# A change to a kernel

A Trainium2 kernel in raw Bass. Each change is traced through the code before it is run; then its result is given, and at the end why.

## The inputs

From the reference program:

~~~python
kernel_name = 'mk_adj_resnorm_d4_adj_r2_62e921'
~~~

The reference program's inputs, by name, type and shape:

~~~text
x: float32 [64, 128, 128]
adj: float32 [64, 128, 128]
L0_gnn_Wq: float32 [128, 128]
L0_gnn_Wk: float32 [128, 128]
L0_gnn_Wv: float32 [128, 128]
L1_gnn_W_l: float32 [128, 128]
L1_gnn_W_r: float32 [128, 128]
L1_gnn_w_attn: float32 [16]
L2_gnn_W1: float32 [256, 128]
L2_gnn_b1: float32 [128]
L2_gnn_W2: float32 [128, 128]
L2_gnn_b2: float32 [128]
L2_gnn_gamma: float32 [128]
L2_gnn_beta: float32 [128]
L3_gnn_weight: float32 [128, 128]
L3_gnn_bias: float32 [128]
~~~

## The kernel

This version passes the check below. Parts that the changes do not touch are left out, as marked.

~~~python
from contextlib import ExitStack
import concourse.bass as bass
from concourse import mybir
F32 = mybir.dt.float32
ALU = mybir.AluOpType
ACT = mybir.ActivationFunctionType
AX = mybir.AxisListType
P = 128
B = 64
HEADS = 8
HF = P // HEADS
SLOPE = 0.2
# ... lines 13 to 19 left out
TILES = 10
ECAP = TILES * P
CHUNK = 512
CHUNKS = -(-ECAP // CHUNK)
Q = 4
# ... lines 25 to 31 left out
class Steps:
    def __init__(self, eng, sem, base=0):
        self.eng, self.sem, self.base, self.n = eng, sem, base, 0
    def add(self, instruction):
        instruction.then_inc(self.sem, 1)
        self.n += 1
    def wait(self):
        self.eng.wait_ge(self.sem, self.base + self.n)
# ... lines 40 to 44 left out
    for pos in range(4):
        step(0, pos, False)
    with eng.Fori(1, NG // 4 - 1) as K:
        for pos in range(4):
# ... lines 49 to 56 left out
def layer0(nc, e):
    c = ExitStack()
    with c:
        def sb(name, shape, dt=F32):
            return c.enter_context(nc.sbuf_tensor("a_" + name, shape, dt))
        def sem(name):
            return c.enter_context(nc.semaphore("a_" + name))
        cur, ident = e.cur, e.ident
        xin, ain, x_in = e.xin, e.ain, e.x_in
        xT = sb("xT", [P, 2, G, P])
# ... lines 67 to 77 left out
        res = sb("res", [P, G, P])
        mean = sb("mean", [P, G])
        junk = sb("junk", [P, 2, P])
        xT_mm, xT_ok, t_mm, t_ok, xv_mm, xv_ok, s_mm = (sem(k) for k in (
            "xT_mm", "xT_ok", "t_mm", "t_ok", "xv_mm", "xv_ok", "s_mm"))
        top_ok, ex_ok, pr_ok, prT_mm, prT_ok, o_mm, cen_ok, sq_ok = (sem(k) for k in (
            "top_ok", "ex_ok", "pr_ok", "prT_mm", "prT_ok", "o_mm", "cen_ok", "sq_ok"))
        res_ok, seq_f, seq_b = sem("res_ok"), sem("seq_f"), sem("seq_b")
        bX, bT, bV, bS, bP, bO = e.banks[:6]
        with nc.Block() as block:
# ... lines 88 to 94 left out
            def _(pe):
                def step(K, pos, inner):
# ... lines 97 to 138 left out
            def _(act):
                def step(K, pos, inner):
                    n = 4 * K + pos
                    f, h = n + 2, n + 1
                    if group(f, inner):
                        act.wait_ge(xT_mm, f + 1)
                        if inner or f >= 2:
                            act.wait_ge(s_mm, f - 1)
                        act.copy(xT[:, pos % 2, :, :], grp(bX)).then_inc(xT_ok, 1)
                    if group(n, inner):
                        act.wait_ge(prT_mm, n + 1)
                        act.copy(prT[:, pos % 2, :, :], grp(bP)).then_inc(prT_ok, 1)
                    if group(h, inner):
                        b = (pos + 1) % 2
                        act.wait_ge(top_ok, h + 1)
                        if inner or h >= 2:
                            act.wait_ge(pr_ok, h - 1)
                        for g in range(G):
                            act.activation(ex[:, b, g, :], sm[:, b, g, :], ACT.Exp, bias=top[:, b, g:g + 1],
                                           accum_out=den[:, b, g:g + 1]).then_inc(ex_ok, 1)
                    if group(f, inner):
                        act.wait_ge(t_mm, f + 1)
                        act.copy(tT[:, pos % 2, :, :], grp(bT)).then_inc(t_ok, 1)
                        act.wait_ge(xv_mm, f + 1)
                        if inner or f >= 4:
                            act.wait_ge(o_mm, f - 3)
                        act.copy(xv[:, (pos + 2) % 4, :, :], grp(bV)).then_inc(xv_ok, 1)
                    if group(n - 1, inner):
                        act.wait_ge(cen_ok, n)
                        for g in range(G):
                            if inner or G * (n - 1) + g >= 2:
                                act.wait_ge(sq_ok, G * (n - 1) + g - 1)
                            act.activation(junk[:, g % 2, :], cur[:, (n - 1) * G + g, :], ACT.Square,
                                           accum_out=e.sqsum[:, bass.ds((n - 1) * G + g, 1)]).then_inc(sq_ok, 1)
                every_group(act, step, 1)
            @block.vector
            def _(v):
                def step(K, pos, inner):
# ... lines 177 to 220 left out
def prepare(nc, e):
    c = ExitStack()
    with c:
        def sem(name):
            return c.enter_context(nc.semaphore("p_" + name))
# ... lines 226 to 229 left out
        bank = e.banks[0]
# ... lines 231 to 260 left out
def packed_buffers(nc, c, tag, slots, row_slots):
    s = Packed()
    def sb(name, shape, dt=F32):
        return c.enter_context(nc.sbuf_tensor(tag + name, shape, dt))
    def sem(name):
        return c.enter_context(nc.semaphore(tag + name))
# ... lines 267 to 270 left out
    s.after = sb("after", [P, ECAP], BF16)
    s.SI = sb("SI", [P, 4, ECAP], F32R)
    s.SIb = sb("SIb", [P, ECAP], BF16)
    s.SJ = sb("SJ", [P, slots, ECAP], F32R)
    s.SIT = sb("SIT", [P, row_slots, TILES, P])
    s.xin = sb("xin", [P, 2, P])
    s.xT = sb("xT", [P, P])
    s.hi = sb("hi", [P, 2 * P], F32R)
    s.lo = sb("lo", [P, 2 * P], F32R)
    s.junk = sb("junk", [P, P])
    s.mean = sb("mean", [P, Q])
    s.res = sb("res", [P, Q, P])
# ... lines 283 to 293 left out
    s.xT_mm = sem("xT_mm")
    s.xT_ok = sem("xT_ok")
    s.p_mm = sem("p_mm")
    s.hi_ok = sem("hi_ok")
    s.lo_ok = sem("lo_ok")
    s.u_mm = sem("u_mm")
# ... lines 300 to 304 left out
def width(k):
    return chunk(k).stop - chunk(k).start
def tiles(k):
    return range(4 * k, min(4 * k + 4, TILES))
def every_step(eng, step, extra):
    step(0, -1, False)
    for pos in range(8):
        step(0, pos, False)
    with eng.Fori(1, B // 8 - 1) as K:
        for pos in range(8):
            step(K, pos, True)
    for n in range(B - 8, B + extra):
        step(n // 8, n % 8, False)
# ... lines 318 to 377 left out
def gather_pairs(pe, s, bank, pos, k):
    w, cs, r = width(k), chunk(k), pos % 4
# ... lines 380 to 383 left out
def residual(v, e, s, z, i):
    part = e.cur[:, bass.ds(Q * i, Q), :]
# ... lines 386 to 402 left out
def layer1_packed(nc, e):
    c = ExitStack()
    with c:
        def sb(name, shape, dt=F32):
            return c.enter_context(nc.sbuf_tensor("b_" + name, shape, dt))
        def sem(name):
            return c.enter_context(nc.semaphore("b_" + name))
# ... lines 410 to 431 left out
        z_ok = sem("z_ok")
# ... lines 433 to 438 left out
        o_mm = sem("o_mm")
        os_ok = sem("os_ok")
        seq_c = sem("seq_c")
        ring = e.banks[0:3]
        bU = e.banks[3:5]
# ... lines 444 to 446 left out
        def summed(n, inner):
            return inner or LAG <= n < B + LAG
# ... lines 449 to 458 left out
        def batches(K, pos):
            return 8 // Q * K + pos // Q
# ... lines 461 to 464 left out
        def pair_bank(pos, k):
            return bU[(pos + k) % 2]
        with nc.Block() as block:
            @block.sync
            def _(sp):
                def step(K, pos, inner):
                    n = 8 * K + pos
                    if inner or 0 <= n < B:
                        if inner or n >= 2:
                            sp.wait_ge(s.c_ok, n - 1)
                        sp.dma_start(s.ain[:, pos % 2, :], e.adj_v[:, n, :]).then_inc(s.a_in[pos % 2], 16)
                    m, b = n - 2, pos % 2
                    if inner or 0 <= m < B:
                        if inner or m >= 2:
                            sp.wait_ge(si_out[b], 16 * (4 * K + (pos - 2) // 2))
                        sp.wait_ge(s.si_ok, n - 1)
                        sp.dma_start(e.si_v[:, m, :], s.SI[:, (pos - 2) % 4, :].bitcast(F32)).then_inc(si_out[b], 16)
                    m, b, r = n - 3, (pos - 3) % 2, (pos - 3) % 8
                    if inner or 0 <= m < B:
                        if inner or m >= 2:
                            sp.wait_ge(sj_out[b], 16 * (4 * K + (pos - 3) // 2))
                            sp.wait_ge(sit_out[b], 16 * (4 * K + (pos - 3) // 2))
                        sp.wait_ge(s.sj_ok, 3 * n - 6)
                        sp.dma_start(e.sj_v[:, m, :], s.SJ[:, r, :].bitcast(F32)).then_inc(sj_out[b], 16)
                        sp.wait_ge(s.sit_ok, 3 * n - 6)
                        sp.dma_start(e.sit_v[:, m, :].rearrange("p (j i) -> p j i", i=P),
                                     s.SIT[:, r, :, :]).then_inc(sit_out[b], 16)
# ... lines 492 to 502 left out
            def _(pe):
# ... lines 504 to 508 left out
                def step(K, pos, inner):
# ... lines 510 to 527 left out
                    if transposed(n, pos, inner):
                        pe.wait_ge(ex_ok, batches(K, pos))
# ... lines 530 to 540 left out
                    if S:
# ... lines 542 to 544 left out
                        for k in range(CHUNKS):
                            if k == 2 and transposed(n, pos, inner):
                                pe.wait_ge(at_ok, batches(K, pos))
# ... lines 548 to 551 left out
                    if A:
                        if pos % Q == 0 and (inner or n > 0):
                            pe.wait_ge(es_ok, batches(K, pos))
                        score(0)
                    if N:
# ... lines 557 to 559 left out
                        pe.transpose(pair_bank(pos, 1)[:, 0:P], s.xin[:, (pos + 1) % 2, :], e.ident[:, :]).then_inc(s.xT_mm, 1)
                    if A:
                        gather(2)
                    if N:
                        pe.wait_ge(s.c_ok, g + 1)
                        pe.wait_ge(s.si_ok, g + 1)
                        for k in range(CHUNKS):
                            if S:
                                pe.wait_ge(w_ok, 3 * m + k + 1)
                            elif k == 2 and transposed(n, pos, inner):
                                pe.wait_ge(at_ok, batches(K, pos))
# ... lines 571 to 573 left out
                    if N:
                        pe.wait_ge(s.xT_ok, g + 1)
                        pe.matmul(pair_bank(pos, 1)[:, 0:2 * P], s.xT[:, :], e.WlrT[:, :, :], start=True, stop=True).then_inc(s.p_mm, 1)
                    if A:
                        score(2)
                    if S:
# ... lines 580 to 586 left out
                        d.then_inc(o_mm, 1)
# ... lines 588 to 598 left out
            def _(act):
                normalise_x(act, e, s, 0, 0, False)
                start_rows(act, e, s, 0, 0, False)
                def step(K, pos, inner):
# ... lines 603 to 607 left out
                    def slope(k):
                        act.wait_ge(s.u_mm, 3 * n + k + 1)
                        if inner or 3 * n + k >= 2:
                            act.wait_ge(e_mm, 3 * n + k - 1)
                        act.mul(vv[:, (pos + k) % 2, 0:width(k)], pair_bank(pos, k)[:, 0:width(k)], SLOPE).then_inc(t_ok, 1)
                    if A:
                        slope(0)
                    if transposed(n, pos, inner):
                        act.wait_ge(at_mm, i)
                        act.copy(aT[:, (pos // Q + 1) % 2, :, :],
                                 ring[2][:, 0:TILES * H].rearrange("p (j c) -> p j c", c=H)).then_inc(at_ok, 1)
                    if A:
                        slope(1)
                    if maximised(n, pos, inner):
                        act.wait_ge(e_mm, 3 * n)
                        if inner or n > Q:
                            act.wait_ge(z_ok, i - 1)
                        act.copy(es[:, :], bE[0:2 * H, 0:ECAP]).then_inc(es_ok, 1)
                    if S:
                        q = (pos - LAG) % Q
                        act.wait_ge(at_ok, softmaxes(K, pos))
                        if inner or m >= 2:
                            act.wait_ge(o_mm, m - 1)
                        act.copy(wt[:, (pos - LAG) % 2, :, P:W],
                                 aT[:, parity(pos), :, HEADS * q:HEADS * (q + 1)]).then_inc(wa_ok, 1)
                    if N:
                        shorten_rows(act, s, K, pos + 1, inner or g >= 1)
                        act.wait_ge(s.xT_mm, g + 1)
                        act.copy(s.xT[:, :], pair_bank(pos, 1)[:, 0:P]).then_inc(s.xT_ok, 1)
# ... lines 637 to 640 left out
                    if N:
                        act.wait_ge(s.p_mm, g + 1)
                        if inner or g >= 1:
                            act.wait_ge(s.u_mm, 3 * g)
                        act.copy(s.hi[:, :], pair_bank(pos, 1)[:, 0:2 * P]).then_inc(s.hi_ok, 1)
                        if inner or g >= 8:
                            act.wait_ge(g_mm, 3 * g - 21)
                        act.copy(grs[:, (pos + 1) % 8, :], pair_bank(pos, 1)[:, P:2 * P]).then_inc(s.hi_ok, 1)
                    if N2:
                        normalise_x(act, e, s, K, pos + 2, inner or n >= 0)
                    if softened(n, pos, inner):
                        act.wait_ge(z_ok, i)
# ... lines 653 to 655 left out
                    if S:
                        act.wait_ge(o_mm, m + 1)
                        if (pos - LAG) % Q == 0 and (inner or m >= 2 * Q):
                            act.wait_ge(s.cen_ok, i - 2)
                        act.copy(os[:, parity(pos), (pos - LAG) % Q, :], ring[0][:, 0:W]).then_inc(os_ok, 1)
                    if N:
                        if inner or g >= 8:
                            act.wait_ge(o_mm, g - 7)
# ... lines 664 to 668 left out
            def _(v):
                number_rows(v, e, s, 0, 0, False)
                select_rows(v, e, s, 0, 0, False)
                def step(K, pos, inner):
# ... lines 673 to 677 left out
                    def bend(k):
                        v.wait_ge(t_ok, 3 * n + k + 1)
                        w, b = width(k), (pos + k) % 2
                        v.tensor_tensor(vv[:, b, 0:w], bU[b][:, 0:w], vv[:, b, 0:w], ALU.max).then_inc(v_ok, 1)
# ... lines 682 to 689 left out
                    if S:
                        v.wait_ge(at_ok, softmaxes(K, pos))
                        if inner or m >= 2:
                            v.wait_ge(o_mm, m - 1)
                        for k in range(CHUNKS):
# ... lines 695 to 697 left out
                            v.tensor_tensor(wt[:, b, 4 * k:4 * k + r, 0:P].rearrange("p r (h f) -> p r h f", h=HEADS),
                                            ring[k][:, 0:P * r].rearrange("p (r h f) -> p r h f", r=r, h=HEADS),
                                            att.unsqueeze(3).broadcast_to([P, r, HEADS, HF]), ALU.mult).then_inc(w_ok, 1)
                    if finished(n, pos, inner):
                        part = os[:, (pos // Q) % 2, :, :]
                        f = Steps(v, seq_c, 7 * (i - 2))
                        v.wait_ge(os_ok, n - LAG)
                        f.add(v.reciprocal(rden[:, :, :], part[:, :, P:W]))
                        f.wait()
                        f.add(v.tensor_tensor(s.res[:, :, :].rearrange("p q (h f) -> p q h f", h=HEADS),
                                              part[:, :, 0:P].rearrange("p q (h f) -> p q h f", h=HEADS),
                                              rden[:, :, :].unsqueeze(3).broadcast_to([P, Q, HEADS, HF]), ALU.mult))
                        f.wait()
                        f.add(v.scalar_tensor_tensor(s.res[:, :, :], s.res[:, :, :], SLOPE, s.res[:, :, :], ALU.mult, ALU.max))
                    if centred(n, pos, inner):
                        f = Steps(v, seq_c, 7 * (i - 2))
# ... lines 714 to 717 left out
                    if softened(n, pos, inner):
                        z.wait()
                        v.tensor_tensor(top[:, :], es[0:H, :], top[:, :], ALU.subtract).then_inc(z_ok, 1)
                    if maximised(n, pos, inner):
                        v.wait_ge(es_ok, i)
                        v.wait_ge(pad_ok, 2)
                        z.add(v.tensor_tensor(mark[:, 1:ECAP], es[H:2 * H, 1:ECAP], es[H:2 * H, 0:ECAP - 1], ALU.subtract))
# ... lines 725 to 731 left out
                    if N:
# ... lines 733 to 736 left out
                        split_low(v, s, pair_bank(pos, 1), K, pos + 1, inner or g >= 1, 2)
# ... lines 738 to 745 left out
                every_step(v, step, LAG + 3)
def layer2_packed(nc, e):
    c = ExitStack()
    with c:
        def sb(name, shape, dt=F32):
            return c.enter_context(nc.sbuf_tensor("c_" + name, shape, dt))
        def sem(name):
            return c.enter_context(nc.semaphore("c_" + name))
# ... lines 754 to 760 stand in the diff
        lo = sb("lo", [P, 2, 2 * P], F32R)
        s.junk = sb("junk", [P, P])
        s.mean = sb("mean", [P, Q])
        s.res = sb("res", [P, Q, P])
        h = sb("h", [P, CHUNKS, CHUNK])
# ... lines 766 to 771 stand in the diff
        sit_in = [sem(f"sit_in{b}") for b in range(4)]
        s.x_ok = sem("x_ok")
        s.xT_mm = sem("xT_mm")
        xT_ok = sem("xT_ok")
        p_mm = sem("p_mm")
        hi_ok = sem("hi_ok")
        lo_ok = sem("lo_ok")
        s.u_mm = sem("u_mm")
        s.cen_ok = sem("cen_ok")
        s.sq_ok = sem("sq_ok")
        h_ok = sem("h_ok")
        y_mm = sem("y_mm")
        ysq_ok = sem("ysq_ok")
        sum_ok = sem("sum_ok")
# ... lines 786 to 798 stand in the diff
            return inner or 1 <= n <= B
        def part(n, pos, inner, k):
            return pos % Q == k % Q and (inner or Q + k <= n <= B + k)
        def batches(K, pos):
            return 8 // Q * K + pos // Q
        def rounds(K, pos):
            return 16 * (2 * K + pos // 4 + 1)
        with nc.Block() as block:
            @block.sync
            def _(sp):
                def step(K, pos, inner):
                    n = 8 * K + pos
                    if inner or 0 <= n < B:
                        if inner or n >= 4:
                            sp.wait_ge(s.u_mm, 3 * n - 9)
                        sp.dma_start(s.SJ[:, pos % 4, :].bitcast(F32), e.sj_v[:, n, :]).then_inc(sj_in[pos % 4], 16)
                        sp.dma_start(s.SI[:, pos % 4, :].bitcast(F32), e.si_v[:, n, :]).then_inc(si_in[pos % 4], 16)
                    m = n - 1
# ... lines 817 to 828 stand in the diff
                    n = 8 * K + pos
                    g = n + 1
                    A, N, S = gathered(n, inner), gathered(n + 1, inner), summed(n, inner)
                    def gather(k):
                        w, cs, r, b = width(k), chunk(k), pos % 4, pos % 2
                        if inner or n >= 1:
                            pe.wait_ge(h_ok, 3 * n + k - 2)
                        pe.matmul(bU[k][:, 0:w], hi[:, b, 0:P], s.SJ[:, r, cs], start=True, stop=False)
                        pe.matmul(bU[k][:, 0:w], lo[:, b, 0:P], s.SJ[:, r, cs], start=False, stop=False)
                        pe.matmul(bU[k][:, 0:w], hi[:, b, P:2 * P], s.SI[:, r, cs], start=False, stop=False)
                        pe.matmul(bU[k][:, 0:w], lo[:, b, P:2 * P], s.SI[:, r, cs], start=False, stop=True).then_inc(s.u_mm, 1)
                    def mlp(k):
                        pe.wait_ge(h_ok, 3 * n + k + 1)
                        if inner or n >= 1:
                            pe.wait_ge(z_ok, 3 * n + k - 2)
                        last = tiles(k).stop - 1
                        pe.matmul(bY[k][:, 0:width(k)], e.ones3[:, :], e.b2x[:, 0:width(k)], start=True, stop=False)
                        for j in tiles(k):
                            a = P * (j - 4 * k)
                            d = pe.matmul(bY[k][:, a:a + P], h[:, k, a:a + P], e.W2c[:, :], start=False, stop=(j == last))
# ... lines 849 to 851 left out
                        pe.wait_ge(sj_in[pos % 4], rounds(K, pos))
                        pe.wait_ge(si_in[pos % 4], rounds(K, pos))
                        gather(0)
                        gather(1)
                    if N:
# ... lines 857 to 863 stand in the diff
                        mlp(1)
                    if N:
# ... lines 866 to 880 stand in the diff
                        mlp(2)
                every_step(pe, step, 7)
            @block.scalar
            def _(act):
                normalise_x(act, e, s, 0, 0, False)
                def step(K, pos, inner):
                    n = 8 * K + pos
                    g = n + 1
                    A, N, N2 = gathered(n, inner), gathered(n + 1, inner), gathered(n + 2, inner)
                    def rectify(k):
                        act.wait_ge(s.u_mm, 3 * n + k + 1)
                        if inner or n >= 1:
                            act.wait_ge(y_mm, 3 * n + k - 2)
                        act.activation(h[:, k, 0:width(k)], bU[k][:, 0:width(k)], ACT.Relu,
                                       bias=e.b1c[:, 0:1]).then_inc(h_ok, 1)
                    def square(k):
                        act.wait_ge(y_mm, 3 * n + k + 1)
                        if inner or n >= 1:
                            act.wait_ge(sum_ok, 3 * n + k - 2)
                        act.activation(ysq[:, k, 0:width(k)], bY[k][:, 0:width(k)], ACT.Square).then_inc(ysq_ok, 1)
                    def root(k):
# ... lines 902 to 915 stand in the diff
                        root(0)
                        square(1)
                    if N:
# ... lines 919 to 927 stand in the diff
                        squares(act, e, s, batches(K, pos) - 2, range(Q // 2, Q))
                    if N2:
                        normalise_x(act, e, s, K, pos + 2, inner or n >= 0)
# ... lines 931 to 936 stand in the diff
                def step(K, pos, inner):
                    n = 8 * K + pos
                    g = n + 1
                    A, N, N2 = gathered(n, inner), gathered(n + 1, inner), gathered(n + 2, inner)
                    def total(k):
                        r = len(tiles(k))
                        v.wait_ge(ysq_ok, 3 * n + k + 1)
                        if inner or n >= 1:
                            v.wait_ge(z_ok, 3 * n + k - 2)
                        v.tensor_reduce(var[:, k, 0:r], ysq[:, k, 0:width(k)].rearrange("p (j f) -> p j f", f=P),
                                        AX.X, ALU.add).then_inc(sum_ok, 1)
                    def scale(k):
                        r = len(tiles(k))
                        v.wait_ge(root_ok, 3 * n + k + 1)
                        v.reciprocal(var[:, k, 0:r], var[:, k, 0:r]).then_inc(inv_ok, 1)
                        v.wait_ge(inv_ok, 3 * n + k + 1)
# ... lines 953 to 983 stand in the diff
                        total(1)
                    if N:
# ... lines 986 to 992 stand in the diff
                    if part(n, pos, inner, 1):
                        q.add(v.tensor_tensor(bb[:, :, :], e.bet[:, :].unsqueeze(1).broadcast_to([P, Q, P]),
                                              e.deg[:, 0, bass.ds(Q * i, Q)].unsqueeze(2).broadcast_to([P, Q, P]), ALU.mult))
                    if part(n, pos, inner, 2):
                        q.add(v.tensor_tensor(own(), own(), e.rstd[:, bass.ds(Q * i, Q)].unsqueeze(2).broadcast_to([P, Q, P]),
                                              ALU.mult))
                    if part(n, pos, inner, 3):
                        q.wait()
                        q.add(v.tensor_reduce(s.mean[:, :], s.res[:, :, :], AX.X, ALU.add))
                    if part(n, pos, inner, 4):
                        q.wait()
                        v.tensor_tensor(own(), s.res[:, :, :], s.mean[:, :].unsqueeze(2).broadcast_to([P, Q, P]),
                                        ALU.subtract).then_inc(s.cen_ok, 1)
# ... lines 1006 to 1008 left out
                every_step(v, step, 7)
class Masks:
    pass
def dense_masks(nc, c, e):
    m = Masks()
    def sb(name, shape):
        return c.enter_context(nc.sbuf_tensor("m_" + name, shape, F32))
# ... lines 1016 to 1023 left out
    banks = e.banks
    with nc.Block() as block:
# ... lines 1026 to 1039 left out
        def _(pe):
            pe.transpose(banks[1][0:HEADS, 0:P], e.hsel[:, :], e.ident[:, :]).then_inc(heads_mm, 1)
            pe.wait_ge(made, 2)
            pe.matmul(banks[2][:, 0:P], rep8[:, :], hselT[:, :], start=True, stop=True).then_inc(diag_mm, 1)
        @block.vector
        def _(v):
            v.wait_ge(masks, 3)
            v.tensor_scalar(m.Wpad[:, P - HEADS:P], e.hsel[:, :], e.wcol[:, 0:1], None, ALU.mult)
            v.tensor_copy(rep8[:, :].rearrange("k (r h) -> k r h", h=HEADS),
                          e.ident[0:HEADS, 0:HEADS].unsqueeze(1).broadcast_to([HEADS, RT, HEADS])).then_inc(made, 1)
            v.wait_ge(heads_mm, 1)
            v.tensor_copy(hselT[:, :], banks[1][0:HEADS, 0:P]).then_inc(made, 1)
            v.wait_ge(diag_mm, 1)
            v.tensor_copy(m.diag[:, :], banks[2][:, 0:P]).then_inc(diag_ok, 1)
            v.wait_ge(diag_ok, 1)
    return m
def layer1_dense(nc, e):
    c = ExitStack()
    with c:
        def sb(name, shape, dt=F32):
            return c.enter_context(nc.sbuf_tensor("gb_" + name, shape, dt))
        def sem(name):
            return c.enter_context(nc.semaphore("gb_" + name))
        cur, ident = e.cur, e.ident
        ain = sb("ain", [P, P])
        xin = sb("xin", [P, P])
        xT = sb("xT", [P, P])
# ... lines 1067 to 1078 left out
        res = sb("res", [P, P])
        mean = sb("mean", [P, 1])
        junk = sb("junk", [P, P])
        (a_in, x_ok, xT_mm, xT_ok, g_mm, gT_ok, lk_ok, lk_used, e_mm, rep_mm, arep_ok, top_ok, ex_ok, a_ok, aT_mm, aT_ok,
         o_mm, od_ok, out_mm, cen_ok, sq_ok, seq_g, seq_s, seq_t) = (sem(k) for k in (
# ... lines 1084 to 1086 left out
        bX, bG, bE, bR, bT, bO, bZ = e.banks[:7]
        masks = dense_masks(nc, c, e)
        NS = P // RS
        with nc.Block() as block:
# ... lines 1091 to 1097 left out
            def _(pe):
                with pe.Fori(0, B) as n:
                    pe.wait_ge(x_ok, n + 1)
                    pe.transpose(bX[:, 0:P], xin[:, :], ident[:, :]).then_inc(xT_mm, 1)
                    pe.wait_ge(xT_ok, n + 1)
                    pe.matmul(bG[:, 0:P], e.WlrT[:, 0, :], xT[:, :], start=True, stop=True)
                    pe.matmul(bG[:, P:2 * P], e.WlrT[:, 1, :], xT[:, :], start=True, stop=True)
                    pe.matmul(bG[:, 2 * P:3 * P], xT[:, :], e.WlrT[:, 1, :], start=True, stop=True).then_inc(g_mm, 1)
                    pe.wait_ge(a_in, 16 * n + 16)
                    pe.wait_ge(gT_ok, n + 1)
                    for t in range(NRT):
# ... lines 1109 to 1120 left out
                        pe.transpose(bT[:, 0:P], ex[:, :], ident[:, :]).then_inc(aT_mm, 1)
                        pe.wait_ge(aT_ok, m + 1)
                        pe.matmul(bO[:, 0:P], aT[:, :], gr[:, :], start=True, stop=True).then_inc(o_mm, 1)
# ... lines 1124 to 1126 left out
            def _(act):
                with act.Fori(0, B) as n:
                    act.wait_ge(xT_mm, n + 1)
                    act.copy(xT[:, :], bX[:, 0:P]).then_inc(xT_ok, 1)
                    act.wait_ge(g_mm, n + 1)
                    act.copy(gT[:, :, :], bG[:, 0:2 * P].rearrange("p (a f) -> p a f", a=2)).then_inc(gT_ok, 1)
                    act.copy(gr[:, :], bG[:, 2 * P:3 * P]).then_inc(seq_g, 1)
                    act.wait_ge(seq_g, n + 1)
                    for t in range(NRT):
# ... lines 1136 to 1139 left out
                        act.copy(aT[:, :], bT[:, 0:P]).then_inc(aT_ok, 1)
# ... lines 1141 to 1144 left out
            def _(v):
                with v.Fori(0, B) as n:
                    v.tensor_copy(xin[:, :], cur[:, n, :]).then_inc(x_ok, 1)
                    v.wait_ge(gT_ok, n + 1)
                    v.wait_ge(seq_g, n + 1)
                    for t in range(NRT):
# ... lines 1151 to 1181 left out
                        v.wait_ge(o_mm, m + 1)
                        v.tensor_tensor(od[:, :], bO[:, 0:P], masks.diag[:, :], ALU.mult).then_inc(od_ok, 1)
# ... lines 1184 to 1195 left out
                    v.tensor_scalar(cur[:, n, :], res[:, :], mean[:, 0:1], None, ALU.subtract).then_inc(cen_ok, 1)
                    v.wait_ge(cen_ok, n + 1)
def layer2_dense(nc, e):
    c = ExitStack()
    with c:
        def sb(name, shape, dt=F32):
            return c.enter_context(nc.sbuf_tensor("gc_" + name, shape, dt))
        def sem(name):
            return c.enter_context(nc.semaphore("gc_" + name))
        cur, ident = e.cur, e.ident
        ain = sb("ain", [P, P])
        aT = sb("aT", [P, P])
        xin = sb("xin", [P, P])
        xT = sb("xT", [P, P])
# ... lines 1210 to 1217 left out
        res = sb("res", [P, P])
# ... lines 1219 to 1225 left out
        bY = (bY0, bY1)
# ... lines 1227 to 1327 left out
def layer3(nc, e):
    c = ExitStack()
    with c:
        def sb(name, shape, dt=F32):
            return c.enter_context(nc.sbuf_tensor("d_" + name, shape, dt))
        def sem(name):
            return c.enter_context(nc.semaphore("d_" + name))
        cur, ident = e.cur, e.ident
# ... lines 1336 to 1341 left out
        res = sb("res", [P, G, P])
# ... lines 1343 to 1347 left out
        norm_ok, sum_ok, root_ok, xd_ok, aT_mm, aT_ok, g_mm, g_ok, o_mm, cen_ok, sq_ok = (
# ... lines 1349 to 1352 left out
        bA, bG, bO = e.banks[:3]
        with nc.Block() as block:
# ... lines 1355 to 1373 left out
            def _(pe):
                def step(K, pos, inner):
                    n = 4 * K + pos
                    f, h = n + 2, n + 1
                    if group(n, inner):
                        pe.wait_ge(g_ok, n + 1)
                        if inner or n > 0:
                            pe.wait_ge(out_read, n)
                        for g in range(G):
                            m = pe.matmul(bO[:, P * g:P * g + P], gT[:, pos % 2, g, :], e.W3[:, :], start=True, stop=True)
                        m.then_inc(o_mm, 1)
                    if group(h, inner):
                        b = (pos + 1) % 2
                        pe.wait_ge(aT_ok, h + 1)
                        pe.wait_ge(xd_ok, h + 1)
                        if inner or h > 0:
                            pe.wait_ge(g_ok, h)
                        for g in range(G):
                            pe.matmul(bG[:, P * g:P * g + P], xd[:, b, g, :], aT[:, b, g, :], start=True, stop=False)
                            m = pe.matmul(bG[:, P * g:P * g + P], xd[:, b, g, :], ident[:, :], start=False, stop=True)
                        m.then_inc(g_mm, 1)
                    if group(f, inner):
                        pe.wait_ge(a_in[(pos + 2) % 4], 16 * (K + (pos + 2) // 4) + 16)
                        if inner or f > 0:
                            pe.wait_ge(aT_ok, f)
                        for g in range(G):
                            m = pe.transpose(bA[:, P * g:P * g + P], ain[:, (pos + 2) % 4, g, :], ident[:, :])
                        m.then_inc(aT_mm, 1)
                every_group(pe, step, 1)
            @block.scalar
            def _(act):
                def step(K, pos, inner):
                    n = 4 * K + pos
                    f, h, fb = n + 2, n + 1, (pos + 2) % 4
                    if group(f, inner):
                        for g in range(G):
                            act.activation(cur[:, f * G + g, :], cur[:, f * G + g, :], ACT.Copy,
                                           scale=e.rstd[:, bass.ds(f * G + g, 1)]).then_inc(norm_ok, 1)
                    if group(h, inner):
                        act.wait_ge(g_mm, h + 1)
                        if inner or h >= 2:
                            act.wait_ge(o_mm, h - 1)
                        act.copy(gT[:, (pos + 1) % 2, :, :], grp(bG)).then_inc(g_ok, 1)
                    if group(f, inner):
                        act.wait_ge(sum_ok, f + 1)
                        act.activation(dg[:, fb, :], dg[:, fb, :], ACT.Sqrt).then_inc(root_ok, 1)
                    if group(n - 1, inner):
                        act.wait_ge(cen_ok, n)
                        if inner or n - 1 > 0:
                            act.wait_ge(sq_ok, G * (n - 1))
                    if group(f, inner):
                        act.wait_ge(aT_mm, f + 1)
                        if inner or f >= 2:
                            act.wait_ge(g_mm, f - 1)
                        act.copy(aT[:, pos % 2, :, :], grp(bA)).then_inc(aT_ok, 1)
                    if group(n - 1, inner):
                        for g in range(G):
                            act.activation(junk[:, g, :], cur[:, (n - 1) * G + g, :], ACT.Square,
                                           accum_out=sums[:, (pos - 1) % 2, g:g + 1]).then_inc(sq_ok, 1)
                    if group(n - 1, inner):
                        act.wait_ge(sq_ok, G * n)
                        if inner or n - 1 >= 2:
                            act.wait_ge(scaled, n - 2)
                        act.activation(scale[:, (pos - 1) % 2, :], sums[:, (pos - 1) % 2, :], ACT.Sqrt,
                                       bias=e.eps[:, 0:1], scale=1.0 / P).then_inc(last_root, 1)
                every_group(act, step, 1)
            @block.vector
            def _(v):
                def step(K, pos, inner):
# ... lines 1443 to 1455 left out
                    if group(n, inner):
                        v.wait_ge(o_mm, n + 1)
# ... lines 1458 to 1464 left out
                    if group(f, inner):
# ... lines 1466 to 1474 left out
                        v.tensor_tensor(xd[:, pos % 2, :, :], cur[:, bass.ds(f * G, G), :],
                                        dg[:, fb, :].unsqueeze(2).broadcast_to([P, G, P]), ALU.mult).then_inc(xd_ok, 1)
                    if group(n, inner):
# ... lines 1478 to 1484 left out
                        v.tensor_tensor(cur[:, bass.ds(n * G, G), :], res[:, :, :],
                                        mean[:, :].unsqueeze(2).broadcast_to([P, G, P]), ALU.subtract).then_inc(cen_ok, 1)
                    if group(n - 1, inner):
                        inverse = scale[:, (pos - 1) % 2, :]
                        part = cur[:, bass.ds((n - 1) * G, G), :]
# ... lines 1490 to 1492 left out
                        v.tensor_tensor(part, part, inverse.unsqueeze(2).broadcast_to([P, G, P]), ALU.mult).then_inc(scaled, 1)
                every_group(v, step, 1)
def roots(nc, e, tag):
    c = ExitStack()
    with c:
        root_ok, rstd_ok = (c.enter_context(nc.semaphore(tag + k)) for k in ("root_ok", "rstd_ok"))
# ... lines 1499 to 1517 left out
def normalise(nc, e, tag):
    c = ExitStack()
    with c:
        root_ok, rstd_ok, scaled = (c.enter_context(nc.semaphore(tag + k)) for k in ("root_ok", "rstd_ok", "scaled"))
        with nc.Block() as block:
# ... lines 1523 to 1527 left out
            def _(v):
# ... lines 1529 to 1531 left out
                with v.Fori(0, NG) as n:
                    part = e.cur[:, bass.ds(n * G, G), :]
                    v.tensor_tensor(part, part, e.rstd[:, bass.ds(n * G, G)].unsqueeze(2).broadcast_to([P, G, P]),
# ... lines 1535 to 1544 left out
def adjacency_stack(nc, x, adj, Wq, Wk, Wv, W_l, W_r, w_attn, W1, b1, W2, b2, gamma, beta,
                    weight, bias, out):
    ctx = ExitStack()
    with ctx:
        def sb(name, shape, dt=F32):
            return ctx.enter_context(nc.sbuf_tensor(name, shape, dt))
        def pb(name, shape, dt=F32):
            return ctx.enter_context(nc.psum_tensor(name, shape, dt))
        def sem(name):
            return ctx.enter_context(nc.semaphore(name))
# ... lines 1555 to 1561 left out
        ident = sb("ident", [P, P])
# ... lines 1563 to 1565 left out
        W1s = sb("W1s", [P, 2, P])
# ... lines 1567 to 1569 left out
        gam = sb("gam", [P, P])
# ... lines 1571 to 1579 left out
        ones3 = sb("ones3", [P, P], BF16)
        b2x = sb("b2x", [P, CHUNK], BF16)
        number1 = sb("number1", [P, ECAP])
        deg = sb("deg", [P, 2, B])
        first = sb("first", [P, B])
# ... lines 1585 to 1591 stand in the diff
        e.x_v = x_v
        e.adj_v = adj_v
        e.out_v = out_v
        e.sj_v = nc.dram_tensor("sj_d", [B, P, ECAP], F32, kind="Internal").ap().rearrange("b p e -> p b e")
        e.sit_v = nc.dram_tensor("sit_d", [B, P, ECAP], F32, kind="Internal").ap().rearrange("b p e -> p b e")
        e.si_v = nc.dram_tensor("si_d", [B, P, ECAP], F32, kind="Internal").ap().rearrange("b p e -> p b e")
        staged = ctx.enter_context(ExitStack())
        e.xin = staged.enter_context(nc.sbuf_tensor("xin", [P, 4, G, P], F32))
        e.ain = staged.enter_context(nc.sbuf_tensor("ain", [P, 4, G, P], F32))
        e.x_in = [sem(f"x_in{b}") for b in range(4)]
        with ExitStack() as c0:
# ... lines 1603 to 1615 left out
            with nc.Block() as block:
                @block.sync
                def _(sp):
                    for k, w in enumerate((Wq, Wk, Wv, W_l, W_r)):
                        sp.dma_start(raw[:, k, :], w).then_inc(weights_in, 16)
                    sp.dma_start(W1s[:, 0, :], W1[P:2 * P, :]).then_inc(weights_in, 16)
                    sp.dma_start(W1s[:, 1, :], W1[0:P, :]).then_inc(weights_in, 16)
                    sp.dma_start(W2c[:, :], W2).then_inc(weights_in, 16)
                    sp.dma_start(W3[:, :], weight).then_inc(weights_in, 16)
                    for dst, v in ((b2r, b2), (gam, gamma), (bet, beta), (bia, bias)):
# ... lines 1626 to 1636 left out
                def _(pool):
                    for t, v in ((ident, 0.0), (eps, EPS)):
# ... lines 1639 to 1657 left out
                def _(pe):
# ... lines 1659 to 1663 left out
                    pe.transpose(banks[0][:, 3 * P:4 * P], raw[:, 4, :], ident[:, :]).then_inc(w_ready, 1)
                @block.vector
                def _(v):
# ... lines 1667 to 1682 left out
                    for k in range(Q):
                        q.add(v.tensor_scalar(put_w[:, k, HEADS * k:HEADS * (k + 1)], hsel[:, :], wcol[:, 0:1], None, ALU.mult))
                        q.add(v.tensor_copy(put_m[:, k, H + HEADS * k:H + HEADS * (k + 1)], mk[:, :].broadcast_to([P, HEADS])))
# ... lines 1686 to 1695 left out
                    q.add(v.tensor_tensor(bp[:, 0, :], b2c[:, :], bh[:, 0, :], ALU.subtract))
# ... lines 1697 to 1699 left out
                    q.add(v.tensor_tensor(bp[:, 1, :], bp[:, 0, :], bh[:, 1, :], ALU.subtract))
# ... lines 1701 to 1703 left out
                    q.add(v.tensor_scalar(pick[:, 0, :], bh[0:3, 0, :], ident[0:3, 0:1], None, ALU.mult))
                    q.wait()
                    for k in (1, 2):
                        q.add(v.scalar_tensor_tensor(pick[:, k, :], bh[0:3, k, :], ident[0:3, k:k + 1], pick[:, k - 1, :],
                                                     ALU.mult, ALU.add))
                        q.wait()
                    q.add(v.tensor_copy(b2x[0:3, :].rearrange("p (r f) -> p r f", f=P),
                                        pick[:, 2, :].unsqueeze(1).broadcast_to([3, CHUNK // P, P])))
# ... lines 1712 to 1716 left out
        e.ident = ident
        e.M = M
        e.WvT = WvT
        e.W1s = W1s
# ... lines 1721 to 1723 left out
        e.gam = gam
# ... lines 1725 to 1735 left out
        e.number1 = number1
        e.deg = deg
        e.first = first
        e.unfirst = unfirst
        e.identb = identb
# ... lines 1741 to 1746 stand in the diff
        prepare(nc, e)
        flag = nc.values_load(general[0:1, 0:1], min_val=0, max_val=1)
        before = nc.snapshot_sems()
        with nc.If(flag > 0):
            middle_general(nc, e)
# ... lines 1752 to 1789 left out
~~~

## The check

Each version is built for the chip and then run in the instruction-level simulator with its race detector on. The run must end, and the outputs must be finite and agree with the reference within bounds. A version can fail by a data race, a semaphore race, a deadlock, NaN or inf, wrong values, a read of memory that it has not written, or a refusal by the build. The simulator fills memory that was never written with NaN and refuses most reads of bytes that still belong to an earlier tile.

## Change 1, to the kernel above

~~~diff
--- before.py
+++ after.py
@@ -754,7 +754,7 @@
         s = Packed()
         s.SI = sb("SI", [P, 4, ECAP], F32R)
         s.SJ = sb("SJ", [P, 4, ECAP], F32R)
-        s.SIT = sb("SIT", [P, 4, TILES, P])
+        s.SIT = sb("SIT", [P, 4, TILES, P], F32R)
         s.xin = sb("xin", [P, 2, P])
         xT = sb("xT", [P, P])
         hi = sb("hi", [P, 2, 2 * P], F32R)
@@ -766,6 +766,8 @@
         ysq = sb("ysq", [P, CHUNKS, CHUNK])
         var = sb("var", [P, CHUNKS, 4])
         z = sb("z", [P, 2, TILES, P])
+        zz = sb("zz", [P, 2, TILES, 2 * P], F32R)
+        rest = sb("rest", [P, Q, P])
         bb = sb("bb", [P, Q, P])
         sj_in = [sem(f"sj_in{b}") for b in range(4)]
         si_in = [sem(f"si_in{b}") for b in range(4)]
@@ -786,13 +788,17 @@
         root_ok = sem("root_ok")
         inv_ok = sem("inv_ok")
         z_ok = sem("z_ok")
+        zh_ok = sem("zh_ok")
+        zl_ok = sem("zl_ok")
+        rest_ok = sem("rest_ok")
         o_mm = sem("o_mm")
         o_read = sem("o_read")
         seq_c = sem("seq_c")
         bU = e.banks[0:3]
-        bP = e.banks[3]
-        bO = e.banks[4]
         bY = e.banks[5:8]
+        bP = bU[2][:, 2 * P:4 * P]
+        bT = bY[2][:, 2 * P:3 * P]
+        bO = e.duo[:, :].rearrange("p (q a f) -> p q a f", q=Q, f=P)
         def gathered(n, inner):
             return inner or 0 <= n < B
         def summed(n, inner):
@@ -817,12 +823,21 @@
                     if inner or 0 <= m < B:
                         if inner or m >= 4:
                             sp.wait_ge(o_mm, m - 3)
-                        sp.dma_start(s.SIT[:, (pos - 1) % 4, :, :],
+                        sp.dma_start(s.SIT[:, (pos - 1) % 4, :, :].bitcast(F32),
                                      e.sit_v[:, m, :].rearrange("p (j i) -> p j i", i=P)).then_inc(sit_in[(pos - 1) % 4], 16)
                 every_step(sp, step, 1)
             @block.gpsimd
             def _(pool):
                 pool.memset(s.junk[:, :], 0.0).then_inc(s.sq_ok, 1)
+                def step(K, pos, inner):
+                    n, b = 8 * K + pos, pos % 2
+                    if inner or 0 <= n < B:
+                        for k in range(CHUNKS):
+                            js = slice(tiles(k).start, tiles(k).stop)
+                            pool.wait_ge(zh_ok, 3 * n + k + 1)
+                            pool.tensor_tensor(zz[:, b, js, P:2 * P], z[:, b, js, :], zz[:, b, js, 0:P].bitcast(F32),
+                                               ALU.subtract).then_inc(zl_ok, 1)
+                every_step(pool, step, 0)
             @block.tensor
             def _(pe):
                 def step(K, pos, inner):
@@ -857,7 +872,7 @@
                         pe.wait_ge(s.x_ok, g + 1)
                         if inner or g >= 1:
                             pe.wait_ge(xT_ok, g)
-                        pe.transpose(bP[:, 0:P], s.xin[:, (pos + 1) % 2, :], e.ident[:, :]).then_inc(s.xT_mm, 1)
+                        pe.transpose(bT[:, :], s.xin[:, (pos + 1) % 2, :], e.ident[:, :]).then_inc(s.xT_mm, 1)
                     if A:
                         mlp(0)
                         gather(2)
@@ -866,15 +881,16 @@
                         pe.wait_ge(xT_ok, g + 1)
                         if inner or g >= 1:
                             pe.wait_ge(lo_ok, g)
-                        pe.matmul(bP[:, P:3 * P], xT[:, :], e.W1s[:, :, :], start=True, stop=True).then_inc(p_mm, 1)
+                        pe.matmul(bP[:, :], xT[:, :], e.W1s[:, :, :], start=True, stop=True).then_inc(p_mm, 1)
                     if S:
-                        m, a = n - 1, P * ((pos - 1) % Q)
-                        pe.wait_ge(z_ok, 3 * n)
+                        m = n - 1
+                        pe.wait_ge(zh_ok, 3 * n)
+                        pe.wait_ge(zl_ok, 3 * n)
                         pe.wait_ge(sit_in[(pos - 1) % 4], 16 * (2 * K + (pos - 1) // 4 + 1))
                         if (pos - 1) % Q == 0 and (inner or m >= Q):
                             pe.wait_ge(o_read, batches(K, pos))
                         for j in range(TILES):
-                            d = pe.matmul(bO[:, a:a + P], s.SIT[:, (pos - 1) % 4, j, :], z[:, (pos - 1) % 2, j, :],
+                            d = pe.matmul(bO[:, (pos - 1) % Q, :, :], s.SIT[:, (pos - 1) % 4, j, :], zz[:, (pos - 1) % 2, j, :],
                                           start=(j == 0), stop=(j == TILES - 1))
                         d.then_inc(o_mm, 1)
                     if A:
@@ -902,14 +918,27 @@
                         sd = var[:, k, 0:len(tiles(k))]
                         act.wait_ge(sum_ok, 3 * n + k + 1)
                         act.activation(sd, sd, ACT.Sqrt, bias=e.eps[:, 0:1], scale=1.0 / P).then_inc(root_ok, 1)
+                    def keep_high(n, b, k):
+                        act.wait_ge(z_ok, 3 * n + k + 1)
+                        if inner or n >= 2:
+                            act.wait_ge(o_mm, n - 1)
+                        act.copy(zz[:, b, tiles(k).start:tiles(k).stop, 0:P],
+                                 z[:, b, tiles(k).start:tiles(k).stop, :]).then_inc(zh_ok, 1)
+                    if part(n, pos, inner, 1):
+                        act.wait_ge(o_mm, n - 1)
+                        if inner or n > Q + 1:
+                            act.wait_ge(o_read, batches(K, pos) - 1)
+                        act.copy(rest[:, :, :], bO[:, :, 1, :]).then_inc(rest_ok, 1)
                     if A:
                         rectify(0)
                         rectify(1)
+                    if summed(n, inner):
+                        keep_high(n - 1, (pos - 1) % 2, 2)
                     if N:
                         act.wait_ge(s.xT_mm, g + 1)
                         if inner or g >= 1:
                             act.wait_ge(p_mm, g)
-                        act.copy(xT[:, :], bP[:, 0:P]).then_inc(xT_ok, 1)
+                        act.copy(xT[:, :], bT[:, :]).then_inc(xT_ok, 1)
                     if A:
                         square(0)
                         rectify(2)
@@ -919,9 +948,10 @@
                         act.wait_ge(p_mm, g + 1)
                         if inner or g >= 2:
                             act.wait_ge(s.u_mm, 3 * g - 3)
-                        act.copy(hi[:, (pos + 1) % 2, :], bP[:, P:3 * P]).then_inc(hi_ok, 1)
+                        act.copy(hi[:, (pos + 1) % 2, :], bP[:, :]).then_inc(hi_ok, 1)
                     if A:
                         root(1)
+                        keep_high(n, pos % 2, 0)
                     if part(n, pos, inner, 5):
                         squares(act, e, s, batches(K, pos) - 2, range(0, Q // 2))
                     if part(n, pos, inner, 6):
@@ -931,6 +961,7 @@
                     if A:
                         square(2)
                         root(2)
+                        keep_high(n, pos % 2, 1)
                 every_step(act, step, 7)
             @block.vector
             def _(v):
@@ -953,31 +984,33 @@
                         v.tensor_tensor(z[:, pos % 2, 4 * k:4 * k + r, :], bY[k][:, 0:width(k)].rearrange("p (j f) -> p j f", f=P),
                                         var[:, k, 0:r].unsqueeze(2).broadcast_to([P, r, P]), ALU.mult).then_inc(z_ok, 1)
                     i = batches(K, pos) - (2 if pos % Q == 0 else 1)
-                    q = Steps(v, seq_c, 6 * i)
+                    q = Steps(v, seq_c, 7 * i)
                     def own():
                         return e.cur[:, bass.ds(Q * i, Q), :]
                     if part(n, pos, inner, 1):
-                        v.wait_ge(o_mm, n - 1)
+                        v.wait_ge(rest_ok, i + 1)
                         if inner or n > Q + 1:
                             v.wait_ge(s.cen_ok, i)
-                        v.tensor_tensor(s.res[:, :, :], bO[:, :].rearrange("p (q f) -> p q f", f=P),
-                                        e.gam[:, :].unsqueeze(1).broadcast_to([P, Q, P]), ALU.mult).then_inc(o_read, 1)
+                        v.tensor_tensor(s.res[:, :, :], bO[:, :, 0, :], rest[:, :, :], ALU.add).then_inc(o_read, 1)
                     if part(n, pos, inner, 2):
                         q.n = 1
                         q.wait()
                         v.wait_ge(o_read, i + 1)
+                        q.add(v.tensor_tensor(s.res[:, :, :], s.res[:, :, :],
+                                              e.gam[:, :].unsqueeze(1).broadcast_to([P, Q, P]), ALU.mult))
+                        q.wait()
                         q.add(v.tensor_tensor(s.res[:, :, :], s.res[:, :, :], bb[:, :, :], ALU.add))
                     if part(n, pos, inner, 3):
-                        q.n = 3
+                        q.n = 4
                         q.wait()
                         q.add(v.tensor_tensor(s.res[:, :, :], s.res[:, :, :], own(), ALU.add))
                     if part(n, pos, inner, 4):
-                        q.n = 5
+                        q.n = 6
                         q.wait()
                         q.add(v.tensor_scalar(s.mean[:, :], s.mean[:, :], 1.0 / P, None, ALU.mult))
                     if A:
                         if inner or n >= 2:
-                            v.wait_ge(o_mm, n - 1)
+                            v.wait_ge(zl_ok, 3 * n - 3)
                         total(0)
                     if A:
                         scale(0)
@@ -986,7 +1019,7 @@
                         v.wait_ge(hi_ok, g + 1)
                         if inner or g >= 2:
                             v.wait_ge(s.u_mm, 3 * g - 3)
-                        v.tensor_tensor(lo[:, (pos + 1) % 2, :], bP[:, P:3 * P], hi[:, (pos + 1) % 2, :].bitcast(F32),
+                        v.tensor_tensor(lo[:, (pos + 1) % 2, :], bP[:, :], hi[:, (pos + 1) % 2, :].bitcast(F32),
                                         ALU.subtract).then_inc(lo_ok, 1)
                     if A:
                         scale(1)
@@ -1585,7 +1618,9 @@
         unfirst = sb("unfirst", [P, B])
         end = sb("end", [P, B])
         general = sb("general", [P, 1], I32)
-        banks = [pb(f"bank{i}", [P, 512]) for i in range(5)]
+        banks = [pb(f"bank{i}", [P, 512]) for i in range(3)]
+        duo = pb("duo", [P, 2 * 512])
+        banks += [duo[:, 512 * i:512 * (i + 1)] for i in range(2)]
         wide = pb("wide", [P, 3 * 512])
         banks += [wide[:, 512 * i:512 * (i + 1)] for i in range(3)]
         e = Shared()
@@ -1741,6 +1776,7 @@
         e.end = end
         e.general = general
         e.wide = wide
+        e.duo = duo
         e.banks = banks
         layer0(nc, e)
         staged.close()
~~~

### Trace

**Step 1. Hunks, in order.**
- SIT becomes F32R. New zz [P,2,10,256] F32R and rest [P,4,128]. New semaphores zh_ok, zl_ok, rest_ok.
- bP moves to `bU[2][:, 2 * P:4 * P]` (bank 2, columns 256..511). bT becomes `bY[2][:, 2 * P:3 * P]` (bank 7, columns 256..383). bO becomes a [P,4,2,128] view of duo (banks 3 and 4).
- The SIT load gets a bitcast. Pool gains a loop writing the low halves of zz.
- PE: the transpose writes bT, the projection writes bP, and the output matmul reads zz.
- ACT: keep_high, the rest copy, xT from bT, hi from bP.
- DVE: res = bO high + rest, the gamma multiply moves to part 2, seq_c has 7 per batch, z reuse waits on zl_ok, and lo reads bP.
- Allocation: 3 banks, duo, wide; e.duo is set.

**Step 2. Space and shapes.** PSUM is 3 + 2 + 3 = 8 banks. duo view: 4·2·128 = 1024 columns, and each q block of 256 stays in one bank (q 0,1 in bank 3; q 2,3 in bank 4). Chunk 2 spans 1280 − 1024 = 256 columns, so bP and bT overlap no byte of gather(2) or mlp(2). SBUF growth is 20480 + 2048 = 22528 bytes, on a layer of about 94 KB before; layer 1 prints SJ and SIT slots of comparable size or more, so space is not close.

**Step 3. Operand legality.** Pool touches only z and zz, both SBUF. DVE's new add has one PSUM operand (bO) and one SBUF operand (rest). The rest copy reads [P,4,128] across two banks, as the old part-1 read took [P,4,128] from one. SIT is filled through a bitcast, as SI and SJ are. zz is written by engines at dtype F32R, as hi and lo are. Nothing printed refuses these.

**Step 4. Is zz written before use and reused safely?** ACT's order gives zh_ok 3n+1 and 3n+2 in step n, and 3n+3 in step n+1 through `keep_high(n - 1, (pos - 1) % 2, 2)`. Pool waits 3n+k+1 for each chunk. For n=0: zh 1, 2, 3, then zl 1, 2, 3. PE in step 1 takes m=0 after `zh_ok, 3 * n` = 3 and zl_ok = 3. For n=8, slot 0 is rewritten after `o_mm, n - 1` = 7, so m=6 has been read. At n=64, keep_high(63, 1, 2) runs with (0−1)%2 = 1 = 63%2. Pool's n ends at 63, and three chunks for each of 64 steps make 192, which is PE's wait at n=64.

**Step 5. z reuse.** DVE before total(0) waits `zl_ok, 3 * n - 3`; at n=2 this is 3, all of n=0. Pool's reads follow zh, so ACT's reads are covered too.

**Step 6. rest and bO.** At n=5 ACT waits o_mm 4 (m=0..3) and DVE waits rest_ok 1 with i=0. PE's m=4 waits o_read 1. At n=9 ACT waits o_read 2−1 = 1. At n=65, o_mm 64 and rest_ok 16. The waits before the overwrites cover ACT's read through rest_ok and then o_read.

**Step 7. seq_c.** Per batch: bb 1, gamma 2, bb add 3, own·rstd 4, res+own 5, reduce 6, mean 7. The presets q.n = 1, 4, 6 match, and base 7·i is consistent.

**Step 8. Could the new waits form a cycle?** ACT in step n waits z_ok 3n for chunk 2 of n−1. DVE needs root(2) of step n−1, already issued on ACT. PE's S in step n waits for that keep_high, which needs u_mm 3n+1 and 3n+2 from gather(0) and gather(1), issued earlier on PE. The rest wait for o_mm n−1 concerns PE's step n−1, before mlp(2), whose y_mm 3n ACT's square(2) already consumed. No cycle appears.

**Step 9. Bank 2: who orders bP against bU[2]?** PE issues gather(2), mlp(1), then `pe.wait_ge(xT_ok, g + 1)` and the bP matmul. ACT's order in step n is rectify(0), rectify(1), keep_high, the xT copy (xT_ok g+1), square(0), rectify(2). rectify(2) reads `bU[2][:, 0:256]`, bank 2, on all 128 partitions. For n=8: the matmul waits xT_ok 10 and lo_ok 9; mlp(1) before it waits h_ok 26, which is rectify(1). rectify(2) raises h_ok to 27, which only mlp(2) awaits, after the matmul. rectify(2) waits u_mm 27 and y_mm 24, not p_mm 10. So a PE write and an ACT read of bank 2 are unordered in both directions. Columns differ, but the Trainium skill's PSUM page says two engines on one bank and quadrant collide even at disjoint columns.

**Step 10. The same question in bank 7.** The transpose in step n writes bT after x_ok n+2 and xT_ok n+1. Both are raised by ACT in step n−1 before `square(2)`. The gathers ahead of it wait at most h_ok 3n−1. Chunk 2 of n−1 is still read from bank 7 by ACT's square(2), and then by DVE's scale(2), which raises z_ok to 3n. That value is first awaited by mlp(2), after the transpose. At n=8, z_ok 24 is not required before the transpose. Two gathers delay the transpose while square, total, root, reciprocal and scale run, but do not order it.

**Step 11. Did the old layout have this pair?** The old bP filled bank 3 alone, with the transpose and projection halves chained by xT_ok. mlp(2) and gather(2) had banks 7 and 2 to themselves. So both conflicts are new. The wait on hi and lo before gather(0) lies in left-out lines; it does not bear on either pair.

**Step 12. Weighing.** Data dependencies, counts and values hold: hi plus lo preserves z. The flaw is bank sharing between PE and the readers of chunk 2. Startup does not hide it, since step 0 already has the bP matmul and rectify(2) unordered. A detector working only on bytes would see no overlap and the kernel would then pass; with bank conflicts counted as races, it should be reported in layer 2. The forecast is a data race through a PSUM bank conflict, bank 2 in step 0 first, with bank 7 following.

Verdict before the run: it fails with a data race (chance of passing: 42 in 100).

### Result

The version failed with a data race.

~~~text
PsumBankConflict: PSUM bank conflict (core 0): Activation READ(bank2) and the earlier PE WRITE(bank2) both use PSUM bank 2, partitions 0-31, and nothing orders them: the earlier instruction is PE instruction #3920 and engine Activation is only synchronized with PE instructions through #3914.
Prior Instruction I-9735 :  PE Matmult wait:S[c_lo_ok]>=1 out=[dt.float32@bank2_set+256:[[512, 128], [1, 256]]] in=[dt.float32@W1s_set:[[256, 128], [1, 256]], dt.float32@c_xT_set:[[128, 128], [1, 128]]] start_tensor_calc=True stop_tensor_calc=True tile_size=(128, 128) tile_position=(0, 0)  update:S[c_p_mm]++1
Current Instruction I-11193 : ACT Activation wait:S[c_u_mm]>=3 out=[dt.float32@c_h_set+1024:[[1536, 128], [1, 256]]] in=[dt.float32@bank2_set:[[512, 128], [1, 256]], dt.float32@b1c_set:[[1, 128], [1, 1]], 1, 0] func=ActivationFunctionType.Relu  update:S[c_h_ok]++1
~~~

## Trying a fix

Step 9 found this: the message's PE write, with `c_lo_ok` at 1, is step 0's `bP` matmul; the Activation read, with `c_u_mm` at 3, is `rectify(2)`. PE needs `h_ok` 3n+3 there, and `z_ok` 3n before step 10's bank 7 transpose.

~~~diff
--- before.py
+++ after.py
@@ -873,4 +873,6 @@
                         if inner or g >= 1:
                             pe.wait_ge(xT_ok, g)
+                        if inner or n >= 1:
+                            pe.wait_ge(z_ok, 3 * n)
                         pe.transpose(bT[:, :], s.xin[:, (pos + 1) % 2, :], e.ident[:, :]).then_inc(s.xT_mm, 1)
                     if A:
@@ -882,4 +884,6 @@
                         if inner or g >= 1:
                             pe.wait_ge(lo_ok, g)
+                        if A:
+                            pe.wait_ge(h_ok, 3 * n + 3)
                         pe.matmul(bP[:, :], xT[:, :], e.W1s[:, :, :], start=True, stop=True).then_inc(p_mm, 1)
                     if S:
~~~

The projection now follows `rectify(2)` of its step, and the transpose follows `square(2)` and `scale(2)` of the step before. No cycle appears: `rectify(2)` needs `gather(2)` and `mlp(0)`, both issued earlier on PE, and `z_ok` 3n likely needs only step n-1. Counts and space do not change. The order of `gather(2)` after the `hi` and `lo` reads rests on left-out lines. A later fault in `duo` or Pool's loop could still show. Chance of passing: 85 in 100.

The patched version passed the check.

The run confirms that the two waits together pass. They cure the shared-bank order: the projection follows `rectify(2)`, and the transpose follows `scale(2)` of the step before. The change stays whole; those overlaps are given up. No run reported bank 7, so the `z_ok` hunk is not proven alone. The forecast guesses at left-out lines for `z_ok` and for the `hi` and `lo` reads. The patched version was not run on a chip.

## Why change 1 failed

The rule is the message's: two engines' accesses to one PSUM bank and partition range must be ordered, whichever columns they use. Before the change `bP` was `e.banks[3]`, which no gather chunk used, so the projection needed no order against `rectify(2)`.

A chip would be exposed too. The Trainium skill's PSUM page says a TensorE write and a ScalarE read of one bank and quadrant collide even at disjoint columns, giving an error status and wrong read data, if they overlap in time (not run).

The trace in hindsight. The forecast before the first run was right. Step 9 decided it, and step 12 placed it correctly in step 0.

Step 9 is false in "which only mlp(2) awaits": `gather(2)` at n=9 also awaits h_ok 27. Step 10 is false in "first awaited by mlp(2)": ACT's `keep_high` for chunk 2 awaits z_ok 3n earlier in step n. Both waits come too late to order the blamed pairs. Step 3's "Pool touches only z and zz" omits the printed memset of `s.junk`, also SBUF.

The result settles step 12's doubt: the checker counts banks, not only bytes. Step 10's bank 7 conflict was never reported by a run; the patched version orders it by the `z_ok` wait. Step 10's x_ok order rests on the unprinted `normalise_x`, and step 11 leaves the hi and lo wait to left-out lines.

To carry over. When a change packs a second PSUM buffer into unused columns of a bank, check that any two engines' accesses to that bank are ordered wherever they share a partition quadrant, one engine's to one buffer and another's to the other included; disjoint columns do not separate them.
